# A change to a kernel

A Trainium2 kernel in raw Bass. Each change is traced through the code before it is run; then its result is given, and at the end why.

## The inputs

The reference program's inputs, by name, type and shape:

~~~text
x: float32 [8, 256, 128]
cond_64: float32 [8, 64]
mask_BxS_bf1: bool [8, 256]
L0_cond_g_norm: float32 [128]
L0_cond_Wq: float32 [128, 1024]
L0_cond_Wkv: float32 [128, 128]
L0_cond_q_scale: float32 [64]
L0_cond_k_scale: float32 [64]
L0_cond_null_attn_bias: float32 [16]
L0_cond_w0: float32 [1, 128]
L0_cond_b0: float32 [128]
L0_cond_g0: float32 [128]
L0_cond_w1: float32 [128, 128]
L0_cond_b1: float32 [128]
L0_cond_g1: float32 [128]
L0_cond_w2: float32 [128, 16]
L0_cond_b2: float32 [16]
L0_cond_Wout: float32 [1024, 128]
L0_cond_g_out: float32 [128]
L0_ffn_clip_x: float32 [1]
L0_ffn_clip_down: float32 [1]
L0_ffn_w_gate: float32 [352, 128]
L0_ffn_w_up: float32 [352, 128]
L0_ffn_w_down: float32 [128, 352]
~~~

## The kernel

This version passes the check below. Parts that the changes do not touch are left out, as marked.

~~~python
from contextlib import ExitStack
import concourse.bass as bass
from concourse import mybir
F32 = mybir.dt.float32
F32R = mybir.dt.float32r
BF16 = mybir.dt.bfloat16
I8 = mybir.dt.int8
I32 = mybir.dt.int32
U8 = mybir.dt.uint8
ALU = mybir.AluOpType
ACT = mybir.ActivationFunctionType
AX = mybir.AxisListType
P = 128
B, N, C = 8, 256, 128
H, D = 16, 64
HP = H // 2
I = 352
IT = -(-I // P)
IL = I - (IT - 1) * P
SCALE = 8.0
EPS = 1e-5
QMAX = 127.0
NEG = -1.0e38
KEYS1 = N + 2
KEYS0 = P + 2
KEYS = KEYS1 + KEYS0
BW = N + 1
TABW = N + P - 1
L_EXP, L_RECIP, L_NORM, L_TRANS, L_EVAC, L_VAL, L_OUT = 1, 2, 2, 5, 6, 8, 9
NULLS = [(par, at, w) for par in range(2) for at, w in ((0, 1), (KEYS1 - 1, 2), (KEYS - 1, 1))]
FLUSH = 15
class Step:
    def __init__(self, b, parity, h, kind="loop"):
        self.b, self.parity, self.h, self.kind = b, parity, h, kind
        self.live = kind != "flush"
        self.next = (b + 1, 1 - parity) if kind in ("loop", "first") else None
        self.prev = (b - 1, 1 - parity) if kind != "first" else None
    def head(self, lag):
        h = self.h - lag
        if h >= 0:
            return (self.b * H + h, self.parity, h) if self.live else None
        return ((self.b - 1) * H + h + H, 1 - self.parity, h + H) if self.kind != "first" else None
    def pair(self, lag):
        h = self.h - lag
        return self.b * HP + h // 2 if h >= 0 else (self.b - 1) * HP + (h + H) // 2
def held(eng, sem, value, passed):
    eng.wait_ge(sem, value)
    eng.sem_inc(passed, 1)
def over_batches(eng, step):
    for h in range(H):
        step(Step(0, 0, h, "first"))
    with eng.Fori(0, (B - 2) // 2) as i:
        for h in range(H):
            step(Step(2 * i + 1, 1, h))
        for h in range(H):
            step(Step(2 * i + 2, 0, h))
    for h in range(H):
        step(Step(B - 1, 1, h, "last"))
    for h in range(FLUSH):
        step(Step(B, 0, h, "flush"))
def build(nc, x, cond, mask, g_norm, Wq, Wkv, q_scale, k_scale, null_bias, w0, b0, g0, w1, b1, g1, w2, b2,
          Wout, g_out, clip_x, clip_down, w_gate, w_up, w_down, out):
    table_dram = nc.dram_tensor("relative_table", [H, TABW], F32, kind="Internal")
    with ExitStack() as ctx:
        def sb(name, shape, dt=F32):
            return ctx.enter_context(nc.sbuf_tensor(name, shape, dt))
        def sem(name):
            return ctx.enter_context(nc.semaphore(name))
# ... lines 69 to 71 left out
        X = sb("X", [P, 2 * B, C])
        gcol = sb("gcol", [P, 1])
        wq = sb("wq", [P, H * D])
        wkv = sb("wkv", [P, 2 * D])
        wout = sb("wout", [P, HP, C])
# ... lines 77 to 83 left out
        unull = sb("unull", [H, C])
# ... lines 85 to 138 left out
        oT = sb("oT", [P, 2, HP, N])
        pnT = sb("pnT", [H, N])
        ost = sb("ost", [P, 2, 6])
        omv = sb("omv", [P, 2, 2])
# ... lines 143 to 164 left out
        bank = [ctx.enter_context(nc.psum_tensor(f"bank{i}", [P, 512], F32)) for i in range(8)]
        score_ps, trans_ps = bank[0:2], bank[2:4]
        val_ps, q_ps, qT_ps, misc = bank[4], bank[5], bank[6], bank[7]
        gate_ps, up_ps, down_ps = bank[0:3], bank[3:6], bank[6:8]
        q_ps0 = [bank[i] for i in (5, 2, 3, 4)]
        ld_x0, ld_x, ld_proj, ld_mlp0, ld_mlp, ld_rows, ld_misc, ld_wout, ld_ffn = (sem(n) for n in (
            "ld_x0", "ld_x", "ld_proj", "ld_mlp0", "ld_mlp", "ld_rows", "ld_misc", "ld_wout", "ld_ffn"))
# ... lines 172 to 175 left out
        proj_ready = sem("proj_ready")
# ... lines 177 to 184 left out
        q_done, q_sq, q_n2, q_clamp, q_rq, q_norm, qT_done, qT_hi, qT_lo = (sem(n) for n in (
            "q_done", "q_sq", "q_n2", "q_clamp", "q_rq", "q_norm", "qT_done", "qT_hi", "qT_lo"))
        s_done, scored, exped, inverted, normed = (sem(n) for n in (
            "s_done", "scored", "exped", "inverted", "normed"))
        pT_done, pT_ready, o_done, oT_ready = (sem(n) for n in ("pT_done", "pT_ready", "o_done", "oT_ready"))
        n_done, n_ready, y_done, y_stat, y_aggr, y_eps, y_rstd, y_norm, yT_done, yT_ready, y_max = (sem(n) for n in (
            "n_done", "n_ready", "y_done", "y_stat", "y_aggr", "y_eps", "y_rstd", "y_norm", "yT_done", "yT_ready",
            "y_max"))
# ... lines 193 to 195 left out
        dve_passed, pool_passed = sem("dve_passed"), sem("pool_passed")
# ... lines 197 to 199 left out
        def row(v):
            return v.partition_broadcast(P)
        def col(v):
            return v.rearrange("(p a) -> p a", a=1)
# ... lines 204 to 235 left out
        def _(pool):
# ... lines 237 to 249 left out
            def power(src, dst, n, width, before, clamped, done, eps):
                before()
                if eps:
                    pool.tensor_scalar(src, src, EPS, 1.0, ALU.add, ALU.mult).then_inc(clamped, 1)
                else:
                    pool.tensor_scalar(src, src, 1e-24, None, ALU.max).then_inc(clamped, 1)
                pool.wait_ge(clamped, n + 1)
                pool.tensor_tensor(dst, src, neghalf[:, 0:width], ALU.pow).then_inc(done, 1)
            def x_power(n):
                power(mv[:, :, 1], rstd[:, :], n, 2, lambda: held(pool, x_aggr, 2 * (n + 1), pool_passed), x_eps, x_rstd, True)
            def k_power(n):
                power(kn2[:, :], rk[:, :], n, 2, lambda: held(pool, k_n2, 2 * (n + 1), pool_passed), k_clamp, k_rk, False)
            def q_power(c, q):
                power(qn2[:, q, :], rq[:, q, :], c, 8, lambda: held(pool, q_n2, c + 1, pool_passed), q_clamp, q_rq, False)
            def y_power(m):
                power(omv[:, :, 1], ors[:, :], m, 2, lambda: held(pool, y_aggr, 2 * (m + 1), pool_passed), y_eps, y_rstd, True)
            def mlp_power(layer):
                pool.wait_ge(mlp_v, 3 + 4 * layer)
                power(mmv[:, :, 1], mrs[:, :], 2 * layer, 2, lambda: None, mlp_p, mlp_p, True)
            mlp_power(0)
            x_power(0)
            pool.dma_start(X[:, 2:, :], x_dram[:, 2:, :]).then_inc(ld_x, 16)
            pool.wait_ge(null_v, 1)
            power(kn2[:, 0:1], rk[:, 0:1], 0, 1, lambda: None, null_p, null_p, False)
            mlp_power(1)
            pool.dma_start(wout[:, :, :], Wout.rearrange("(k p) c -> p k c", p=P)).then_inc(ld_wout, 16)
            k_power(0)
            pool.wait_ge(ld_rows, 16 * 2)
            pool.tensor_copy(bias[:, :, 0:1], nb[:, :].unsqueeze(2)).then_inc(w_p, 1)
            for q in range(4):
                q_power(q, q)
            def step(s):
                if s.next:
                    n, _ = s.next
                    if s.h == 1:
                        x_power(n)
                    if s.h == 5:
                        k_power(n)
                    if s.h in (3, 6, 9, 12):
                        q_power(4 * n + s.h // 3 - 1, s.h // 3 - 1)
                if s.prev and s.h == 11:
                    y_power(s.prev[0])
                if head := s.head(L_NORM):
                    g, par, h = head
                    held(pool, inverted, g + 1, pool_passed)
                    for t, cols in ((1, slice(0, N + 1)), (0, slice(KEYS1, KEYS1 + P + 1))):
                        pool.tensor_scalar(prob[:, par, h, cols], prob[:, par, h, cols], rrow[:, par, h, t:t + 1],
                                           1.0, ALU.mult, ALU.mult).then_inc(normed, 1)
            over_batches(pool, step)
            for k in range(2):
# ... lines 300 to 303 left out
        def _(act):
            for dst, src in ((w0b[:, :], row(w0[0])), (b0b[:, :], row(b0)), (g0b[:, :], row(g0)), (w1s[:, :], w1)):
                act.dma_start(dst, src).then_inc(ld_mlp0, 16)
            def xT_evac(n, par):
                act.wait_ge(xT_done, n + 1)
                act.copy(xT[par][:, :], misc[:, 0:N]).then_inc(xT_ready, 1)
                act.copy(xTr[:, :], misc[:, 0:N][:, ::-1]).then_inc(xT_ready, 1)
            def kv_evac(n):
                act.wait_ge(kv_done, n + 1)
                act.copy(kv[:, :, :], misc[:, N:2 * N].rearrange("p (t c) -> p t c", t=2)).then_inc(kv_ready, 1)
            def v_copy(n, par):
                if not isinstance(n, int) or n > 1:
                    act.wait_ge(o_done, HP * (n - 1))
                act.wait_ge(kv_ready, n + 1)
                act.copy(val[par][:, :, :], kv[:, :, D:2 * D]).then_inc(v_ready, 1)
            def kT_evac_hi(n, par):
                act.wait_ge(kT_done, n + 1)
                keysT = misc[:, :].rearrange("p (a k) -> p a k", a=2)
                act.copy(kTh[par][:, :, 1:N + 1], keysT).then_inc(kT_hi, 1)
                act.copy(kTh[par][:, :, KEYS1 + 1:KEYS1 + P + 1], keysT[:, :, P:N]).then_inc(kT_hi, 1)
            def q_square(c, ps):
                act.wait_ge(q_done, c + 1)
                act.wait_ge(q_n2, c) if not isinstance(c, int) or c > 0 else None
                act.activation(sq[:, :, :], ps[:, :].rearrange("p (h d) -> p h d", d=D), ACT.Square).then_inc(q_sq, 1)
            def qT_evac_hi(c, q, par):
                act.wait_ge(qT_done, c + 1)
                act.copy(qTh[par][:, 4 * (q // 2):4 * (q // 2) + 4, P * (q % 2):P * (q % 2) + P],
                         qT_ps[:, :].rearrange("p (k i) -> p k i", k=4)).then_inc(qT_hi, 1)
            def mlp_silu(layer):
                act.wait_ge(mlp_v, 5 + 4 * layer)
                act.activation(hid[:, :, :], hidn[:, :, :], ACT.Silu).then_inc(mlp_a, 1)
                act.wait_ge(mlp_t, 2 * layer + 1)
                act.copy(hidT[:, :], bank[0][:, 0:N]).then_inc(mlp_a, 1)
# ... lines 337 to 342 left out
            for par, at, w in NULLS:
                act.copy(kTh[par][:, :, at:at + w],
                         misc[:, 0:2 * P].rearrange("p (a k) -> p a k", a=2)[:, :, 0:w]).then_inc(null_a, 1)
            q_square(1, q_ps0[1])
            kT_evac_hi(0, 0)
# ... lines 348 to 352 left out
            def ffn_weights(h):
                if h in (8, 9, 10):
                    k = h - 8
                    act.wait_ge(w_t, k + 1)
                    act.copy(wT[:, k, :, :], misc[:, 0:IT * P].rearrange("p (t c) -> p t c", t=IT)).then_inc(w_a, 1)
                if h == 11:
                    act.wait_ge(w_t, 5)
                    act.copy(sdrow[:, :], misc[:, 0:C]).then_inc(w_a, 1)
                    act.copy(unull[:, :], misc[0:H, C:2 * C]).then_inc(w_a, 1)
                if h == 12:
                    act.activation(sig[:, :], clips[:, :], ACT.Exp, scale=-1.0).then_inc(w_a, 1)
            def step(s):
                if head := s.head(L_EXP):
                    g, par, h = head
                    for t, cols in ((1, slice(0, N + 1)), (0, slice(KEYS1, KEYS1 + P + 1))):
                        act.wait_ge(scored, 2 * g + (1 if t else 2))
                        act.activation(prob[:, par, h, cols], score[:, h % 4, cols], ACT.Exp, scale=-1.0,
                                       bias=negmax[:, par, h, t:t + 1],
                                       accum_out=rowsum[:, par, h, t:t + 1]).then_inc(exped, 1)
                if head := s.head(L_EVAC):
                    g, par, h = head
                    act.wait_ge(pT_done, g + 1)
                    pair = s.pair(L_EVAC)
                    if not isinstance(pair, int) or pair > 1:
                        act.wait_ge(o_done, pair - 1)
                    act.copy(pT[:, h % 4, :], trans_ps[h % 2][:, 0:3 * P]).then_inc(pT_ready, 1)
                if s.next:
                    n, par = s.next
                    if s.h == 2:
                        xT_evac(n, par)
                    if s.h == 3:
                        kv_evac(n)
                    if s.h == 6:
                        kT_evac_hi(n, par)
                    if s.h == 9:
                        v_copy(n, par)
                    if s.h in (2, 5, 8, 11):
                        q_square(4 * n + s.h // 3, q_ps)
                    if s.h in (5, 8, 11, 14):
                        q = (s.h - 5) // 3
                        qT_evac_hi(4 * n + q, q, par)
                if s.kind == "first":
                    if s.h in (1, 4):
                        qT_evac_hi(2 + s.h // 4, 2 + s.h // 4, 0)
                    ffn_weights(s.h)
                if s.prev and s.h == 9:
                    m, _ = s.prev
                    act.wait_ge(n_done, m + 1)
                    act.copy(pnT[:, :], misc[0:H, N:2 * N]).then_inc(n_ready, 1)
            over_batches(act, step)
            for k in range(4):
# ... lines 404 to 416 left out
        def _(pe):
            def xT_make(n):
                pe.wait_ge(x_norm, 2 * (n + 1))
                for t in range(2):
                    last = pe.transpose(misc[:, t * P:t * P + P], xn[:, t, :], ident[:, :])
                last.then_inc(xT_done, 1)
            def kv_make(n):
                pe.wait_ge(xT_ready, 2 * (n + 1))
                for t in range(2):
                    last = pe.matmul(misc[:, N + t * P:N + t * P + P], xTr[:, t * P:t * P + P], wkv[:, :],
                                     start=True, stop=True)
                last.then_inc(kv_done, 1)
            def kT_make(n):
                pe.wait_ge(kz_ready, n + 1)
                for a in range(2):
                    for t in range(2):
                        last = pe.transpose(misc[:, a * N + t * P:a * N + t * P + P], kz[:, t, a * P:a * P + P],
                                            ident[:, :])
                last.then_inc(kT_done, 1)
            def q_make(n, q, par, ps):
                c = 4 * n + q
                if not isinstance(c, int) or c >= 4:
                    pe.wait_ge(q_norm, c)
                pe.wait_ge(xT_ready, 2 * n + 1)
                pe.matmul(ps[:, :], xT[par][:, P * (q % 2):P * (q % 2) + P],
                          wq[:, 512 * (q // 2):512 * (q // 2) + 512], start=True, stop=True).then_inc(q_done, 1)
            def qT_make(c):
                pe.wait_ge(q_norm, c + 1)
                if not isinstance(c, int) or c > 0:
                    pe.wait_ge(qT_lo, c)
                for k in range(4):
                    last = pe.transpose(qT_ps[:, k * P:k * P + P], qn[:, 2 * k:2 * k + 2, :].rearrange("p a d -> p (a d)"),
                                        ident[:, :])
                last.then_inc(qT_done, 1)
            def mlp_turn(layer):
                pe.wait_ge(mlp_a, 2 * layer + 1)
                for t in range(2):
                    last = pe.transpose(bank[0][:, t * P:t * P + P], hid[:, t, :], ident[:, :])
                last.then_inc(mlp_t, 1)
                pe.wait_ge(mlp_a, 2 * layer + 2)
            pe.wait_ge(consts, 3)
            pe.wait_ge(ld_mlp0, 16 * 4)
            mlp_turn(0)
            for t in range(2):
                last = pe.matmul(bank[1][:, t * P:t * P + P], hidT[:, t * P:t * P + P], w1s[:, :], start=True, stop=True)
            last.then_inc(mlp_t, 1)
            xT_make(0)
            pe.wait_ge(proj_ready, 1)
            kv_make(0)
            mlp_turn(1)
            pe.wait_ge(ld_mlp, 16 * 4)
            pe.matmul(bank[1][0:H, 0:N], w2s[:, :], hidT[:, :], start=True, stop=True).then_inc(mlp_t, 1)
            pe.wait_ge(proj_ready, 2)
            q_make(0, 0, 0, q_ps0[0])
            q_make(0, 1, 0, q_ps0[1])
            pe.wait_ge(kv_ready, 1)
            pe.wait_ge(null_v, 2)
            for a in range(2):
                last = pe.transpose(misc[:, a * P:a * P + P], kz[:, 0, a * P:a * P + P], ident[:, :])
            last.then_inc(null_t, 1)
            q_make(0, 2, 0, q_ps0[2])
            pe.wait_ge(null_v, 2 + len(NULLS))
            kT_make(0)
            q_make(0, 3, 0, q_ps0[3])
            for q in range(2):
                qT_make(q)
            pe.wait_ge(mask_ready, 3)
            pe.wait_ge(mlp_v, 11)
            def ffn_weights(h):
                if h in (8, 9, 10):
                    k = h - 8
                    pe.wait_ge(w_v, 5 + k)
                    pe.wait_ge(kT_lo, 4)
                    if k:
                        pe.wait_ge(w_a, k)
                    for t in range(IT):
                        last = pe.matmul(misc[:, t * P:t * P + P], wintb[:, k, t, :], identb[:, :],
                                         start=True, stop=True)
                    last.then_inc(w_t, 1)
                if h == 11:
                    pe.wait_ge(w_a, 3)
                    pe.wait_ge(w_v, 10)
                    pe.matmul(misc[:, 0:C], wrow[:, 2, 0, :], ident[:, :], start=True, stop=True).then_inc(w_t, 1)
                    pe.wait_ge(ld_wout, 16)
                    for k in range(HP):
                        last = pe.matmul(misc[0:H, C:2 * C], vnull[:, k, :], wout[:, k, :], start=k == 0,
                                         stop=k == HP - 1)
                    last.then_inc(w_t, 1)
                if h == 15:
                    pe.wait_ge(w_a, 5)
            def step(s):
                if s.live:
                    g = s.b * H + s.h
                    ps = score_ps[s.h % 2]
                    k, a = s.h // 2, s.h % 2
                    if s.h == 0:
                        pe.wait_ge(kT_lo, 2 * (s.b + 1))
                        pe.wait_ge(qT_lo, 2 if s.kind == "first" else 4 * (s.b + 1))
                    if s.h == HP and s.kind == "first":
                        pe.wait_ge(qT_lo, 4)
                    if not isinstance(g, int) or g > 1:
                        pe.wait_ge(scored, 2 * g - 2)
                    pe.matmul(ps[:, 0:KEYS], ones_row[:, :], mrow[:, s.b, :], start=True, stop=True)
                    for t, c0, c1 in ((1, 0, KEYS1), (0, KEYS1, KEYS)):
                        for qq, kk in ((qTh, kTh), (qTh, kTl), (qTl, kTh)):
                            last = pe.matmul(ps[:, c0:c1], qq[s.parity][:, k, t * P:t * P + P],
                                             kk[s.parity][:, a, c0:c1], start=False, stop=qq is qTl,
                                             skip_group_check=True)
                    last.then_inc(s_done, 1)
                if head := s.head(L_TRANS):
                    g, par, h = head
                    pe.wait_ge(normed, 2 * g + 2)
                    if not isinstance(g, int) or g > 1:
                        pe.wait_ge(pT_ready, g - 1)
                    for k, c0 in enumerate((KEYS1 + 1, P + 1, 1)):
                        last = pe.transpose(trans_ps[h % 2][:, k * P:k * P + P], prob[:, par, h, c0:c0 + P], ident[:, :])
                    last.then_inc(pT_done, 1)
                if s.h % 2 and (head := s.head(L_VAL)):
                    g, par, h = head
                    pe.wait_ge(pT_ready, g + 1)
                    if h == 1:
                        pe.wait_ge(v_ready, (s.b if s.h >= L_VAL else s.b - 1) + 1)
                    pair = s.pair(L_VAL)
                    if not isinstance(pair, int) or pair > 0:
                        pe.wait_ge(oT_ready, pair)
                    for blk, c0, c1, i0 in ((1, 0, N, 0), (0, N, N + P, P)):
                        for a in range(2):
                            last = pe.matmul(val_ps[a * D:a * D + D, i0:N], val[par][:, blk, :],
                                             pT[:, (h - 1 + a) % 4, c0:c1], start=blk == 1, stop=blk == 0,
                                             skip_group_check=True)
                    last.then_inc(o_done, 1)
                if s.kind == "first":
                    if s.h in (1, 3):
                        qT_make(2 + s.h // 2)
                    ffn_weights(s.h)
                if s.next:
                    n, par = s.next
                    if s.h == 2:
                        if not isinstance(n, int):
                            pe.wait_ge(yT_ready, n - 1)
                        xT_make(n)
                    if s.h == 3:
                        kv_make(n)
                    if s.h == 6:
                        kT_make(n)
                    if s.h in (2, 5, 8, 11):
                        q_make(n, s.h // 3, par, q_ps)
                    if s.h in (5, 8, 11, 14):
                        qT_make(4 * n + (s.h - 5) // 3)
                if s.prev:
                    m, par = s.prev
                    if s.h == 9:
                        if s.next:
                            pe.wait_ge(kT_lo, 2 * (s.b + 2))
                        else:
                            pe.wait_ge(yT_ready, m + 1)
                        for t, at in ((0, KEYS1), (1, 0)):
                            last = pe.transpose(misc[0:H, N + t * P:N + t * P + P], prob[:, par, :, at], ident[:, :])
                        last.then_inc(n_done, 1)
                    if s.h == 10:
                        pe.wait_ge(n_ready, m + 1)
                        pe.wait_ge(oT_ready, HP * (m + 1))
                        for t in range(2):
                            for k in range(HP):
                                pe.matmul(misc[:, t * P:t * P + P], oT[:, par, k, t * P:t * P + P], wout[:, k, :],
                                          start=k == 0, stop=False)
                            last = pe.matmul(misc[:, t * P:t * P + P], pnT[:, t * P:t * P + P], unull[:, :],
                                             start=False, stop=True)
                        last.then_inc(y_done, 1)
                    if s.h == 13:
                        pe.wait_ge(y_norm, 2 * (m + 1))
                        for t in range(2):
                            last = pe.transpose(misc[:, t * P:t * P + P], yn[:, t, :], ident[:, :])
                        last.then_inc(yT_done, 1)
            over_batches(pe, step)
            for k in range(4):
                pe.wait_ge(xq_ready, k + 1)
                for f in range(IT):
                    n = k * IT + f
                    if k:
                        pe.wait_ge(h_ready, n - IT + 1)
                    pe.matmul(gate_ps[f][:, :], wT[:, 0, f, :], xqb[:, 512 * k:512 * k + 512], start=True, stop=True)
                    pe.matmul(up_ps[f][:, :], wT[:, 1, f, :], xqb[:, 512 * k:512 * k + 512],
                              start=True, stop=True).then_inc(gu_done, 1)
            pe.wait_ge(hq_ready, IT)
            for k in range(4):
# ... lines 603 to 611 left out
        def _(dve):
            def x_stats(n):
                for t in range(2):
                    dve.bn_stats(stat[:, t, :], X[:, 2 * n + t, :]).then_inc(x_stat, 1)
                held(dve, x_stat, 2 * (n + 1), dve_passed)
                for t in range(2):
                    dve.bn_aggr(mv[:, t, :], stat[:, t, :]).then_inc(x_aggr, 1)
            def x_normalise(n):
                dve.wait_ge(x_rstd, n + 1)
                dve.wait_ge(x_aggr, 2 * (n + 1))
                for t in range(2):
                    dve.tensor_scalar(xn[:, t, :], X[:, 2 * n + t, :], mv[:, t, 0:1], rstd[:, t:t + 1],
                                      ALU.subtract, ALU.mult).then_inc(x_norm, 1)
            def k_norm2(n):
                dve.wait_ge(kv_ready, n + 1)
                for t in range(2):
                    dve.tensor_tensor_reduce(ksq[:, t, :], kv[:, t, 0:D], kv[:, t, 0:D], 1.0, 0.0,
                                             ALU.mult, ALU.add, kn2[:, t:t + 1]).then_inc(k_n2, 1)
            def k_scale_out(src, t):
                dst = kz[:, t, :].rearrange("p (a r) -> p a r", r=D)[:, 0::3, :]
                return dve.scalar_tensor_tensor(dst, src.unsqueeze(1).broadcast_to([P, 2, D]), rk[:, t:t + 1],
                                                qks[:, :].unsqueeze(1).broadcast_to([P, 2, D]), ALU.mult, ALU.mult)
            def k_normalise(n):
                dve.wait_ge(k_rk, n + 1)
                for t in range(2):
                    last = k_scale_out(kv[:, t, 0:D], t)
                last.then_inc(kz_ready, 1)
            def kT_evac_lo(n, par):
                dve.wait_ge(kT_hi, 2 * (n + 1))
                keysT = misc[:, :].rearrange("p (a k) -> p a k", a=2)
                for c0, k0, w in ((1, 0, N), (KEYS1 + 1, P, P)):
                    dve.tensor_tensor(kTl[par][:, :, c0:c0 + w], keysT[:, :, k0:k0 + w],
                                      kTh[par][:, :, c0:c0 + w].bitcast(F32), ALU.subtract).then_inc(kT_lo, 1)
            def q_norm2(c, q):
                dve.wait_ge(q_sq, c + 1)
                dve.tensor_reduce(qn2[:, q, :], sq[:, :, :], AX.X, ALU.add).then_inc(q_n2, 1)
            def q_normalise(c, q, ps):
                dve.wait_ge(q_rq, c + 1)
                if not isinstance(c, int) or c > 0:
                    dve.wait_ge(qT_done, c)
                dve.tensor_tensor(qn[:, :, :], ps[:, :].rearrange("p (h d) -> p h d", d=D),
                                  rq[:, q, :].unsqueeze(2).broadcast_to([P, 8, D]), ALU.mult).then_inc(q_norm, 1)
            def qT_evac_lo(c, q, par):
                dve.wait_ge(qT_hi, c + 1)
                dst = (slice(None), slice(4 * (q // 2), 4 * (q // 2) + 4), slice(P * (q % 2), P * (q % 2) + P))
                dve.tensor_tensor(qTl[par][dst], qT_ps[:, :].rearrange("p (k i) -> p k i", k=4),
                                  qTh[par][dst].bitcast(F32), ALU.subtract).then_inc(qT_lo, 1)
            def mlp_norm(k, g):
                layer = k // 4
                dve.wait_ge(mlp_v, k)
                for t in range(2):
                    last = dve.bn_stats(mst[:, t, :], hid[:, t, :])
                last.then_inc(w_v, 1)
                dve.wait_ge(w_v, layer + 1)
                for t in range(2):
                    last = dve.bn_aggr(mmv[:, t, :], mst[:, t, :])
                last.then_inc(mlp_v, 1)
                dve.wait_ge(mlp_p, 2 * layer + 2)
                for t in range(2):
                    last = dve.tensor_scalar(hidn[:, t, :], hid[:, t, :], mmv[:, t, 0:1], mrs[:, t:t + 1],
                                             ALU.subtract, ALU.mult)
                last.then_inc(mlp_v, 1)
                dve.wait_ge(mlp_v, k + 2)
                dve.tensor_tensor(hidn[:, :, :], hidn[:, :, :], g[:, :].unsqueeze(1).broadcast_to([P, 2, C]),
                                  ALU.mult).then_inc(mlp_v, 1)
            dve.wait_ge(iota_done, 1)
            dve.tensor_copy(pos[:, :], pos_i[:, :]).then_inc(mlp_v, 1)
# ... lines 679 to 688 left out
            dve.tensor_scalar(mrow[0:1, :, 1:N + 1], mask_v[:, :, ::-1], 1.0, -NEG, ALU.subtract,
                              ALU.mult).then_inc(mask_ready, 1)
            dve.tensor_scalar(mrow[0:1, :, KEYS1 + 1:KEYS1 + P + 1], mask_v[:, :, ::-1][:, :, P:N], 1.0, -NEG,
                              ALU.subtract, ALU.mult).then_inc(mask_ready, 1)
            dve.wait_ge(ld_x0, 16)
            x_stats(0)
            dve.wait_ge(ld_proj, 16 * 6)
            dve.tensor_scalar(wkv[:, :], wkv[:, :], gcol[:, 0:1], None, ALU.mult).then_inc(proj_ready, 1)
            dve.tensor_tensor_reduce(ksq[:, 0, :], condk[:, :], condk[:, :], 1.0, 0.0, ALU.mult, ALU.add,
                                     kn2[:, 0:1]).then_inc(null_v, 1)
            x_normalise(0)
            dve.wait_ge(mlp_t, 2)
            dve.wait_ge(ld_mlp, 16 * 4)
            dve.tensor_tensor(hid[:, :, :], bank[1][:, 0:N].rearrange("p (t c) -> p t c", t=2),
                              b1b[:, :].unsqueeze(1).broadcast_to([P, 2, C]), ALU.add).then_inc(mlp_v, 1)
            mlp_norm(6, g1b)
            dve.tensor_scalar(wq[:, :], wq[:, :], gcol[:, 0:1], None, ALU.mult).then_inc(proj_ready, 1)
            dve.scalar_tensor_tensor(qks[:, :], qs[:, :], SCALE, ks[:, :], ALU.mult, ALU.mult).then_inc(proj_ready, 1)
            dve.wait_ge(consts, 10)
            dve.tensor_copy(identb[:, :], ident[:, :]).then_inc(mlp_v, 1)
            dve.wait_ge(proj_ready, 3)
            dve.wait_ge(null_p, 2)
            k_scale_out(condk[:, :], 0).then_inc(null_v, 1)
            k_norm2(0)
            q_norm2(0, 0)
            dve.wait_ge(mlp_t, 4)
            dve.tensor_scalar(table[:, P - 1:TABW], bank[1][0:H, 0:N], b2c[:, 0:1], None, ALU.add).then_inc(mlp_v, 1)
            dve.wait_ge(null_a, len(NULLS))
            for par, at, w in NULLS:
                dve.tensor_tensor(kTl[par][:, :, at:at + w],
                                  misc[:, 0:2 * P].rearrange("p (a k) -> p a k", a=2)[:, :, 0:w],
                                  kTh[par][:, :, at:at + w].bitcast(F32), ALU.subtract).then_inc(null_v, 1)
            k_normalise(0)
# ... lines 722 to 730 left out
            def ffn_weights(h):
                if h == 3:
                    dve.wait_ge(ld_ffn, 16 * 7)
                    dve.tensor_reduce(wmax[:, 0:2, :], wrow[:, 0:2, :, :], AX.X, ALU.max,
                                      apply_absolute_value=True).then_inc(w_v, 1)
                if h == 4:
                    dve.tensor_reduce(wmax[:, 2, 0:1], wrow[:, 2, :, :].rearrange("p t c -> p (t c)"), AX.X, ALU.max,
                                      apply_absolute_value=True).then_inc(w_v, 1)
                    dve.wait_ge(w_v, 4)
                    dve.tensor_copy(wmax[:, 2, 1:IT], wmax[:, 2, 0:1].broadcast_to([P, IT - 1])).then_inc(ffn_w, 1)
                    dve.wait_ge(ffn_w, 1)
                    dve.tensor_scalar(wsc[:, :, :], wmax[:, :, :], 1.0 / QMAX, 1e-30, ALU.mult,
                                      ALU.max).then_inc(ffn_w, 1)
                    dve.wait_ge(ffn_w, 2)
                    dve.reciprocal(winv[:, :, :], wsc[:, :, :]).then_inc(ffn_w, 1)
                if h in (5, 6, 7):
                    k = h - 5
                    dve.wait_ge(ffn_w, 3)
                    dve.tensor_tensor(wint[:, k, :, :], wrow[:, k, :, :],
                                      winv[:, k, :].unsqueeze(2).broadcast_to([P, IT, P]), ALU.mult).then_inc(ffn_w, 1)
                    dve.wait_ge(ffn_w, 4 + k)
                    dve.tensor_copy(wintb[:, k, :, :], wint[:, k, :, :]).then_inc(w_v, 1)
                if h == 8:
                    dve.tensor_copy(wrow[:, 2, 0, :], wsc[:, 2, 0:1].broadcast_to([P, P])).then_inc(w_v, 1)
                    dve.wait_ge(ld_misc, 16 * 3)
                    for a in range(2):
                        dst = vnull[a * D:a * D + D, :, :].rearrange("p k h -> p (k h)")[:, a::H + 2]
                        dve.tensor_copy(dst, vcol[a * D:a * D + D, 0:1].broadcast_to([D, HP])).then_inc(w_v, 1)
                if h == 15:
                    dve.wait_ge(w_a, 6)
                    dve.tensor_scalar(sig[:, :], sig[:, :], 1.0, None, ALU.add).then_inc(ffn_w, 1)
                    dve.wait_ge(ffn_w, 7)
                    dve.reciprocal(sig[:, :], sig[:, :]).then_inc(ffn_w, 1)
            dve.wait_ge(w_p, 1)
            def step(s):
                if s.live:
                    g = s.b * H + s.h
                    if s.kind == "first" and s.h % 4 == 0:
                        dve.wait_ge(ld_bias[s.h // 4], 16)
                    held(dve, s_done, g + 1, dve_passed)
                    ps, par, slot = score_ps[s.h % 2], s.parity, s.h % 4
                    for t, c0, w in ((1, 0, N + 1), (0, KEYS1, P + 1)):
                        dve.tensor_tensor_reduce(score[:, slot, c0:c0 + w], ps[:, c0:c0 + w], bias[:, s.h, 0:w],
                                                 -1.0, -3.0 * NEG, ALU.add, ALU.min,
                                                 negmax[:, par, s.h, t:t + 1]).then_inc(scored, 1)
                if head := s.head(L_RECIP):
                    g, par, h = head
                    dve.wait_ge(exped, 2 * g + 2)
                    dve.reciprocal(rrow[:, par, h, :], rowsum[:, par, h, :]).then_inc(inverted, 1)
                if s.h % 2 == 0 and (head := s.head(L_OUT)):
                    g, par, h = head
                    pair = s.pair(L_OUT)
                    dve.wait_ge(o_done, pair + 1)
                    dve.tensor_copy(oT[:, par, h // 2, :], val_ps[:, 0:N]).then_inc(oT_ready, 1)
                if s.next:
                    n, par = s.next
                    if s.h == 0:
                        if s.kind == "first":
                            dve.wait_ge(ld_x, 16)
                        x_stats(n)
                    if s.h == 1:
                        x_normalise(n)
                    if s.h == 4:
                        k_norm2(n)
                    if s.h == 5:
                        k_normalise(n)
                    if s.h == 7:
                        kT_evac_lo(n, par)
                    if s.h in (3, 6, 9, 12):
                        q_norm2(4 * n + s.h // 3 - 1, s.h // 3 - 1)
                    if s.h in (4, 7, 10, 13):
                        q = (s.h - 4) // 3
                        q_normalise(4 * n + q, q, q_ps)
                    if s.h in (6, 9, 12, 15):
                        q = (s.h - 6) // 3
                        qT_evac_lo(4 * n + q, q, par)
                if s.kind == "first":
                    if s.h in (0, 1):
                        q_normalise(2 + s.h, 2 + s.h, q_ps0[2 + s.h])
                    if s.h in (2, 5):
                        q = 2 + s.h // 5
                        qT_evac_lo(q, q, 0)
                    ffn_weights(s.h)
                if s.prev:
                    m, _ = s.prev
                    if s.h == 11:
                        dve.wait_ge(y_done, m + 1)
                        for t in range(2):
                            dve.bn_stats(ost[:, t, :], misc[:, t * P:t * P + P]).then_inc(y_stat, 1)
                        held(dve, y_stat, 2 * (m + 1), dve_passed)
                        for t in range(2):
                            dve.bn_aggr(omv[:, t, :], ost[:, t, :]).then_inc(y_aggr, 1)
                    if s.h == 12:
                        dve.wait_ge(y_rstd, m + 1)
                        for t in range(2):
                            dve.tensor_scalar(yn[:, t, :], misc[:, t * P:t * P + P], omv[:, t, 0:1], ors[:, t:t + 1],
                                              ALU.subtract, ALU.mult).then_inc(y_norm, 1)
                    if s.h == 14:
                        dve.wait_ge(yT_done, m + 1)
                        dve.tensor_scalar(yT[:, bass.ds(m * N, N)], misc[:, 0:N], gout[:, 0:1], None, ALU.mult)\
                           .then_inc(yT_ready, 1)
                        dve.wait_ge(yT_ready, m + 2)
                        dve.tensor_reduce(ymax[:, bass.ds(m, 1)], yT[:, bass.ds(m * N, N)], AX.X, ALU.max,
                                          apply_absolute_value=True).then_inc(y_max, 1)
            over_batches(dve, step)
            def scales(k):
                dve.wait_ge(f_p, k + 1)
                dve.scalar_tensor_tensor(asc[:, k:k + 1], sig[:, k:k + 1], 1.0 / QMAX, gmax[:, k:k + 1], ALU.mult,
                                         ALU.mult).then_inc(f_v, 1)
                dve.wait_ge(f_v, 2 + 4 * k)
                dve.reciprocal(ainv[:, k:k + 1], asc[:, k:k + 1]).then_inc(f_v, 1)
                dve.wait_ge(f_v, 3 + 4 * k)
            def h_absmax(n):
                k, f = n // IT, n % IT
                dve.wait_ge(h_ready, n + 1)
                dve.tensor_reduce(hmax[:, f, k:k + 1], hT[:, f, 512 * k:512 * k + 512], AX.X, ALU.max,
                                  apply_absolute_value=True).then_inc(hmax_ready, 1)
            dve.wait_ge(y_max, B)
            dve.tensor_reduce(amax[:, 0:1], ymax[:, :], AX.X, ALU.max).then_inc(f_v, 1)
            scales(0)
            dve.tensor_scalar(sgu[:, :, :], wsc[:, 0:2, :], asc[:, 0:1], None, ALU.mult).then_inc(f_v, 1)
            for k in range(4):
                cols = slice(512 * k, 512 * k + 512)
                dve.tensor_scalar(xq[:, cols], yT[:, cols], ainv[:, 0:1], None, ALU.mult).then_inc(x8, 1)
            for k in range(4):
                cols = slice(512 * k, 512 * k + 512)
                dve.wait_ge(x8, k + 1)
                dve.tensor_copy(xqb[:, cols], xq[:, cols]).then_inc(xq_ready, 1)
            for k in range(4):
                for f in range(IT):
                    n = k * IT + f
                    dve.wait_ge(gate_ready, n + 1)
                    dve.scalar_tensor_tensor(hT[:, f, 512 * k:512 * k + 512], up_ps[f][:, :], sgu[:, 1, f:f + 1],
                                             gate[:, n % 2, :], ALU.mult, ALU.mult).then_inc(h_ready, 1)
                    if n:
                        h_absmax(n - 1)
# ... lines 867 to 870 left out
            for f in range(IT):
                dve.tensor_scalar(hq[:, f, :], hT[:, f, :], ainv[:, 1:2], None, ALU.mult).then_inc(f_v, 1)
            dve.tensor_scalar(sds[:, :], sdrow[:, :], asc[:, 1:2], None, ALU.mult).then_inc(f_v, 1)
            dve.wait_ge(f_v, 11)
            for k in range(4):
                dve.wait_ge(down_done, k + 1)
                dve.tensor_tensor(res[:, 4 * k:4 * k + 4, :], down_ps[k % 2][:, :].rearrange("p (j c) -> p j c", j=4),
                                  sds[:, :].unsqueeze(1).broadcast_to([P, 4, C]), ALU.mult).then_inc(scaled, 1)
                dve.wait_ge(scaled, k + 1)
                dve.tensor_tensor(res[:, 4 * k:4 * k + 4, :], res[:, 4 * k:4 * k + 4, :], X[:, 4 * k:4 * k + 4, :],
                                  ALU.add).then_inc(res_ready, 1)
_INS = ['x', 'cond_64', 'mask_BxS_bf1', 'L0_cond_g_norm', 'L0_cond_Wq', 'L0_cond_Wkv', 'L0_cond_q_scale',
# ... lines 883 to 885 left out
_OUTS = [((B, N, C), 'float32')]
def kernel(**inputs):
# ... lines 888 to 893 left out
    for name in _INS:
        a = _np.ascontiguousarray(inputs[name])
        arrays[f"in_{name}_dram"] = a
        args.append(nc.dram_tensor(f"in_{name}_dram", a.shape, _mybir.dt.from_np(a.dtype), kind="ExternalInput").ap())
    for i, (shape, dtype) in enumerate(_OUTS):
        dt = _mybir.dt.from_np(_np.dtype(dtype))
        args.append(nc.dram_tensor(f"out_{i}_dram", shape, dt, kind="ExternalOutput").ap())
# ... lines 901 to 905 left out
~~~

## The check

Each version is built for the chip and then run in the instruction-level simulator with its race detector on. The run must end, and the outputs must be finite and agree with the reference within bounds. A version can fail by a data race, a semaphore race, a deadlock, NaN or inf, wrong values, a read of memory that it has not written, or a refusal by the build. The simulator fills memory that was never written with NaN and refuses most reads of bytes that still belong to an earlier tile.

## Change 1, to the kernel above

~~~diff
--- before.py
+++ after.py
@@ -27,8 +27,9 @@
 BW = N + 1
 TABW = N + P - 1
 L_EXP, L_RECIP, L_NORM, L_TRANS, L_EVAC, L_VAL, L_OUT = 1, 2, 2, 5, 6, 8, 9
+Q_NORM2, Q_NORMALISE, Q_TRANS, Q_LOW = 1, 2, 3, 4
 NULLS = [(par, at, w) for par in range(2) for at, w in ((0, 1), (KEYS1 - 1, 2), (KEYS - 1, 1))]
-FLUSH = 15
+FLUSH = 16
 class Step:
     def __init__(self, b, parity, h, kind="loop"):
         self.b, self.parity, self.h, self.kind = b, parity, h, kind
@@ -40,6 +41,13 @@
         if h >= 0:
             return (self.b * H + h, self.parity, h) if self.live else None
         return ((self.b - 1) * H + h + H, 1 - self.parity, h + H) if self.kind != "first" else None
+    def quarter(self, lag):
+        h = self.h - lag
+        if h % 4 != 2 or not (self.next if h >= 0 else self.kind in ("loop", "last")):
+            return None
+        n, parity = self.next if h >= 0 else (self.b, self.parity)
+        q = h % H // 4
+        return 4 * n + q, q, parity
     def pair(self, lag):
         h = self.h - lag
         return self.b * HP + h // 2 if h >= 0 else (self.b - 1) * HP + (h + H) // 2
@@ -281,13 +289,14 @@
             def step(s):
                 if s.next:
                     n, _ = s.next
-                    if s.h == 1:
+                    if s.h == 0:
                         x_power(n)
                     if s.h == 5:
                         k_power(n)
-                    if s.h in (3, 6, 9, 12):
-                        q_power(4 * n + s.h // 3 - 1, s.h // 3 - 1)
-                if s.prev and s.h == 11:
+                if quarter := s.quarter(Q_NORM2):
+                    c, q, _ = quarter
+                    q_power(c, q)
+                if s.prev and s.h == 12:
                     y_power(s.prev[0])
                 if head := s.head(L_NORM):
                     g, par, h = head
@@ -378,7 +387,7 @@
                     act.copy(pT[:, h % 4, :], trans_ps[h % 2][:, 0:3 * P]).then_inc(pT_ready, 1)
                 if s.next:
                     n, par = s.next
-                    if s.h == 2:
+                    if s.h == 1:
                         xT_evac(n, par)
                     if s.h == 3:
                         kv_evac(n)
@@ -386,11 +395,10 @@
                         kT_evac_hi(n, par)
                     if s.h == 9:
                         v_copy(n, par)
-                    if s.h in (2, 5, 8, 11):
-                        q_square(4 * n + s.h // 3, q_ps)
-                    if s.h in (5, 8, 11, 14):
-                        q = (s.h - 5) // 3
-                        qT_evac_hi(4 * n + q, q, par)
+                if quarter := s.quarter(0):
+                    q_square(quarter[0], q_ps)
+                if quarter := s.quarter(Q_TRANS):
+                    qT_evac_hi(*quarter)
                 if s.kind == "first":
                     if s.h in (1, 4):
                         qT_evac_hi(2 + s.h // 4, 2 + s.h // 4, 0)
@@ -463,11 +471,11 @@
             xT_make(0)
             pe.wait_ge(proj_ready, 1)
             kv_make(0)
+            pe.wait_ge(proj_ready, 2)
+            q_make(0, 0, 0, q_ps0[0])
             mlp_turn(1)
             pe.wait_ge(ld_mlp, 16 * 4)
             pe.matmul(bank[1][0:H, 0:N], w2s[:, :], hidT[:, :], start=True, stop=True).then_inc(mlp_t, 1)
-            pe.wait_ge(proj_ready, 2)
-            q_make(0, 0, 0, q_ps0[0])
             q_make(0, 1, 0, q_ps0[1])
             pe.wait_ge(kv_ready, 1)
             pe.wait_ge(null_v, 2)
@@ -511,9 +519,9 @@
                     k, a = s.h // 2, s.h % 2
                     if s.h == 0:
                         pe.wait_ge(kT_lo, 2 * (s.b + 1))
-                        pe.wait_ge(qT_lo, 2 if s.kind == "first" else 4 * (s.b + 1))
-                    if s.h == HP and s.kind == "first":
-                        pe.wait_ge(qT_lo, 4)
+                        pe.wait_ge(qT_lo, 4 * s.b + 2)
+                    if s.h == HP:
+                        pe.wait_ge(qT_lo, 4 * s.b + 4)
                     if not isinstance(g, int) or g > 1:
                         pe.wait_ge(scored, 2 * g - 2)
                     pe.matmul(ps[:, 0:KEYS], ones_row[:, :], mrow[:, s.b, :], start=True, stop=True)
@@ -551,7 +559,7 @@
                     ffn_weights(s.h)
                 if s.next:
                     n, par = s.next
-                    if s.h == 2:
+                    if s.h == 1:
                         if not isinstance(n, int):
                             pe.wait_ge(yT_ready, n - 1)
                         xT_make(n)
@@ -559,10 +567,10 @@
                         kv_make(n)
                     if s.h == 6:
                         kT_make(n)
-                    if s.h in (2, 5, 8, 11):
-                        q_make(n, s.h // 3, par, q_ps)
-                    if s.h in (5, 8, 11, 14):
-                        qT_make(4 * n + (s.h - 5) // 3)
+                    if s.h % 4 == 2:
+                        q_make(n, s.h // 4, par, q_ps)
+                if quarter := s.quarter(Q_TRANS):
+                    qT_make(quarter[0])
                 if s.prev:
                     m, par = s.prev
                     if s.h == 9:
@@ -573,17 +581,17 @@
                         for t, at in ((0, KEYS1), (1, 0)):
                             last = pe.transpose(misc[0:H, N + t * P:N + t * P + P], prob[:, par, :, at], ident[:, :])
                         last.then_inc(n_done, 1)
-                    if s.h == 10:
-                        pe.wait_ge(n_ready, m + 1)
-                        pe.wait_ge(oT_ready, HP * (m + 1))
-                        for t in range(2):
-                            for k in range(HP):
-                                pe.matmul(misc[:, t * P:t * P + P], oT[:, par, k, t * P:t * P + P], wout[:, k, :],
-                                          start=k == 0, stop=False)
-                            last = pe.matmul(misc[:, t * P:t * P + P], pnT[:, t * P:t * P + P], unull[:, :],
-                                             start=False, stop=True)
-                        last.then_inc(y_done, 1)
-                    if s.h == 13:
+                    if s.h in (10, 11):
+                        t = s.h - 10
+                        if t == 0:
+                            pe.wait_ge(n_ready, m + 1)
+                            pe.wait_ge(oT_ready, HP * (m + 1))
+                        for k in range(HP):
+                            pe.matmul(misc[:, t * P:t * P + P], oT[:, par, k, t * P:t * P + P], wout[:, k, :],
+                                      start=k == 0, stop=False)
+                        pe.matmul(misc[:, t * P:t * P + P], pnT[:, t * P:t * P + P], unull[:, :],
+                                  start=False, stop=True).then_inc(y_done, 1)
+                    if s.h == 14:
                         pe.wait_ge(y_norm, 2 * (m + 1))
                         for t in range(2):
                             last = pe.transpose(misc[:, t * P:t * P + P], yn[:, t, :], ident[:, :])
@@ -696,13 +704,13 @@
             dve.tensor_scalar(wkv[:, :], wkv[:, :], gcol[:, 0:1], None, ALU.mult).then_inc(proj_ready, 1)
             dve.tensor_tensor_reduce(ksq[:, 0, :], condk[:, :], condk[:, :], 1.0, 0.0, ALU.mult, ALU.add,
                                      kn2[:, 0:1]).then_inc(null_v, 1)
+            dve.tensor_scalar(wq[:, :], wq[:, :], gcol[:, 0:1], None, ALU.mult).then_inc(proj_ready, 1)
             x_normalise(0)
             dve.wait_ge(mlp_t, 2)
             dve.wait_ge(ld_mlp, 16 * 4)
             dve.tensor_tensor(hid[:, :, :], bank[1][:, 0:N].rearrange("p (t c) -> p t c", t=2),
                               b1b[:, :].unsqueeze(1).broadcast_to([P, 2, C]), ALU.add).then_inc(mlp_v, 1)
             mlp_norm(6, g1b)
-            dve.tensor_scalar(wq[:, :], wq[:, :], gcol[:, 0:1], None, ALU.mult).then_inc(proj_ready, 1)
             dve.scalar_tensor_tensor(qks[:, :], qs[:, :], SCALE, ks[:, :], ALU.mult, ALU.mult).then_inc(proj_ready, 1)
             dve.wait_ge(consts, 10)
             dve.tensor_copy(identb[:, :], ident[:, :]).then_inc(mlp_v, 1)
@@ -763,6 +771,12 @@
                     dve.reciprocal(sig[:, :], sig[:, :]).then_inc(ffn_w, 1)
             dve.wait_ge(w_p, 1)
             def step(s):
+                if s.next and s.h == 0:
+                    if s.kind == "first":
+                        dve.wait_ge(ld_x, 16)
+                    x_stats(s.next[0])
+                if s.next and s.h == 1:
+                    x_normalise(s.next[0])
                 if s.live:
                     g = s.b * H + s.h
                     if s.kind == "first" and s.h % 4 == 0:
@@ -784,26 +798,20 @@
                     dve.tensor_copy(oT[:, par, h // 2, :], val_ps[:, 0:N]).then_inc(oT_ready, 1)
                 if s.next:
                     n, par = s.next
-                    if s.h == 0:
-                        if s.kind == "first":
-                            dve.wait_ge(ld_x, 16)
-                        x_stats(n)
-                    if s.h == 1:
-                        x_normalise(n)
                     if s.h == 4:
                         k_norm2(n)
                     if s.h == 5:
                         k_normalise(n)
                     if s.h == 7:
                         kT_evac_lo(n, par)
-                    if s.h in (3, 6, 9, 12):
-                        q_norm2(4 * n + s.h // 3 - 1, s.h // 3 - 1)
-                    if s.h in (4, 7, 10, 13):
-                        q = (s.h - 4) // 3
-                        q_normalise(4 * n + q, q, q_ps)
-                    if s.h in (6, 9, 12, 15):
-                        q = (s.h - 6) // 3
-                        qT_evac_lo(4 * n + q, q, par)
+                if quarter := s.quarter(Q_NORM2):
+                    c, q, _ = quarter
+                    q_norm2(c, q)
+                if quarter := s.quarter(Q_NORMALISE):
+                    c, q, _ = quarter
+                    q_normalise(c, q, q_ps)
+                if quarter := s.quarter(Q_LOW):
+                    qT_evac_lo(*quarter)
                 if s.kind == "first":
                     if s.h in (0, 1):
                         q_normalise(2 + s.h, 2 + s.h, q_ps0[2 + s.h])
@@ -813,19 +821,19 @@
                     ffn_weights(s.h)
                 if s.prev:
                     m, _ = s.prev
-                    if s.h == 11:
-                        dve.wait_ge(y_done, m + 1)
+                    if s.h == 12:
+                        dve.wait_ge(y_done, 2 * (m + 1))
                         for t in range(2):
                             dve.bn_stats(ost[:, t, :], misc[:, t * P:t * P + P]).then_inc(y_stat, 1)
                         held(dve, y_stat, 2 * (m + 1), dve_passed)
                         for t in range(2):
                             dve.bn_aggr(omv[:, t, :], ost[:, t, :]).then_inc(y_aggr, 1)
-                    if s.h == 12:
+                    if s.h == 13:
                         dve.wait_ge(y_rstd, m + 1)
                         for t in range(2):
                             dve.tensor_scalar(yn[:, t, :], misc[:, t * P:t * P + P], omv[:, t, 0:1], ors[:, t:t + 1],
                                               ALU.subtract, ALU.mult).then_inc(y_norm, 1)
-                    if s.h == 14:
+                    if s.h == 15:
                         dve.wait_ge(yT_done, m + 1)
                         dve.tensor_scalar(yT[:, bass.ds(m * N, N)], misc[:, 0:N], gout[:, 0:1], None, ALU.mult)\
                            .then_inc(yT_ready, 1)
~~~

### Trace

1. Hunks in order.
- Constants: lags `Q_NORM2, Q_NORMALISE, Q_TRANS, Q_LOW = 1, 2, 3, 4`; `FLUSH` 15 to 16.
- `Step.quarter`: new index helper for query quarters.
- Pool: `x_power` from h 1 to 0, `q_power` by quarter, `y_power` from 11 to 12.
- ACT: `xT_evac` from 2 to 1; `q_square` and `qT_evac_hi` by quarter.
- PE prologue: `q_make(0, 0)` and its `proj_ready` wait move before `mlp_turn(1)`; bank 5.
- PE scores: `qT_lo` waits split into 4b+2 at h 0 and 4b+4 at h 8.
- PE loop: `xT_make` at 1, `q_make` at 2, 6, 10, 14, `qT_make` by quarter; y in two halves at 10 and 11 with two `y_done` increments; y transposes at 14; misc (bank 7).
- DVE prologue: the `wq` scaling moves before `x_normalise(0)`.
- DVE loop: `x_stats` and `x_normalise` move to the start of the step; quarter stages; y stages at 12, 13, 15, with `y_done` waited at 2(m+1).

2. `quarter`. Lag 0 fires at h = 2, 6, 10, 14 with q = 0..3 of batch n. Lag 1: 3, 7, 11, 15. Lag 2: 4, 8, 12, then h = 0 of the next batch, where h − lag = −2, −2 % 4 = 2, −2 % 16 // 4 = 3, and the batch is `self.b`, `self.parity`. Lag 3: 5, 9, 13, then 1. Lag 4: 6, 10, 14, then 2. Kind "first" returns None for negative h, so quarters of batch 0 stay with the prologue code. "last" takes only the carried q = 3 of batch 7, parity 1, which matches `next` of step b = 6, parity 0. "flush" returns None. Each stage therefore runs four times per batch 1..7, in order of c. The tuple order (c, q, parity) fits `qT_evac_hi(*quarter)` and `qT_evac_lo(*quarter)`.

3. Do the heads read a quarter before it is written? Quarters 0 and 1 fill pairs 0..3 (`4 * (q // 2)`), which are heads 0..7. Quarters 2 and 3 fill heads 8..15. At h 0 the wait 4b+2 covers both halves of pairs 0..3; for b = 1 that is 6, after c = 4 and 5. At h 8, 4b+4 = 8 needs c = 7, whose low part is written at DVE h 2 of batch 1. `qT_lo` follows `qT_hi`, so `qTh` is covered too. For b = 0 the values are the former 2 and 4. The late q = 3 write goes to heads 8..15 of the current parity, last read in batch b − 2; its `qT_done` comes from PE after those matmuls, and the Trainium skill says matmuls complete in program order. No stale read.

4. Can the carried chain lock? DVE h 0 `q_normalise(4b+3)` waits `q_rq` from Pool h 15, which waits `q_n2` from DVE h 15, which waits `q_sq` from ACT h 14, which waits `q_done` from PE h 14. It also waits `qT_done` ≥ 4b+3, given by PE at h 13. PE h 1 waits `q_norm` from DVE h 0 and `qT_lo` from DVE h 14. ACT h 1 evacuates, DVE h 2 finishes. `q_make(n, 0)` at PE h 2 waits `q_norm` ≥ 4n, reached at DVE h 0; later quarters at 6, 10, 14 wait for normalises at 4, 8, 12. Every edge points backwards.

5. First batch, where old and new schedules meet. DVE h 0 waits `ld_x`, which Pool issued before its loop; then `x_stats(1)`. Pool h 0 runs `x_power(1)`; DVE h 1 starts with `x_normalise(1)`. PE h 1 does `qT_make(2)` (needs `q_norm` 3 from DVE h 0), then `xT_make(1)`. ACT h 1 does `xT_evac(1)` and then `qT_evac_hi(2)`; neither producer waits on that ACT pair. DVE h 1 `q_normalise(3)` needs `qT_done` 3, from PE h 1. PE h 2 `q_make(1, 0)` needs `q_norm` 4 from DVE h 1. PE h 5 `qT_make(4)` needs `qT_lo` 4, from `qT_evac_lo(3)` at DVE h 5, which needs only ACT h 4 and PE h 3, besides the score already issued at h 5. No cycle.

6. Is misc still being read when `xT_make` now writes at h 1? The preceding y transpose result is read at DVE h 15 by `yT`. `dve.wait_ge(yT_ready, m + 2)` follows one increment for m, so the count carries one initial increment, and after batch m it is m+2. At step b, n = b+1 and the latest m is b−2, giving b = n−1: exactly `pe.wait_ge(yT_ready, n - 1)`. In batch 0, `kT_lo` ≥ 2 at PE h 0 closes the prologue use of misc. For batch 1, PE waits `w_a` 5 at h 15 of batch 0. That closes the write, and the bank conflict with it.

7. The split y. t = 0 at h 10 ends with `stop=True` before t = 1 starts at h 11. The Trainium skill's PSUM page says a starting matmul clears bits over the bank, not data, so finished t = 0 sums survive. Between the halves PE writes scores, `trans_ps` and `val_ps`, none in misc. `n_ready` is waited before the first half, so ACT has left the bank. DVE waits 2(m+1) `y_done`, meaning both halves; PE is the only printed incrementer. `pnT` is rewritten at ACT h 9 of the next batch after a later `n_done`; `oT` of this parity is rewritten two batches later. Order holds.

8. Moved y tail: Pool `y_power` at 12 follows `y_aggr` of DVE 12; DVE 13 waits `y_rstd`; PE 14 waits `y_norm`; DVE 15 waits `yT_done`. DVE h 12 waits PE h 11, and PE h 13's `qT_make` needs DVE's h 12 normalise, placed before the y wait. With `FLUSH = 16` the h 15 stage of m = 7 runs, so `y_max` reaches B. Other flush heads at h 15 have lag ≤ 9, so `head` gives None.

9. Moved x stages: `xn` is rewritten at DVE h 1. Its last reader, `xT_make(n-1)`, is behind `kv_ready`, which DVE waited in `k_norm2(n-1)`. `mv` and `stat` are reused a batch later on DVE, with `x_rstd` having closed Pool's use. `xTr` and `xT[par]` at ACT h 1: `kv_done` of n−1 was waited by `kv_evac`, and `xT[par]` readers belong to batch n−2. Clean.

10. Prologue. `proj_ready` now counts `wkv` 1, `wq` 2, `qks` 3; PE's 1 and 2 and DVE's 3 still mean those tensors. `wq` is scaled after the same `ld_proj` wait. `q_make(0, 0)` needs `xT_ready` 1, already implied by `kv_make`, and writes bank 5, while the MLP uses banks 0 and 1. ACT's order for `q_square(0)` is partly left out; the move only makes `q_done` earlier and adds no new wait on ACT to PE.

11. `qn2`, `rq`, `sq`, `qn`: `sq` waits `q_n2` ≥ c, `qn` waits `qT_done` ≥ c. `rq[:, 3]` is overwritten by Pool at h 15 after `q_n2`, while its former reader ran at DVE h 0 and its `qn` was consumed by `qT_done` waits in between. No reuse gap.

12. Weighing: no fault was found. The riskiest access is `xT_make` at h 1 into misc right after the h 15 read, closed by `pe.wait_ge(yT_ready, n - 1)`; next is the carried q = 3, closed by the 4b+4 wait at h 8. The forecast is a pass, with a residue for left-out prologue lines.

Verdict before the run: it passes the check (chance of passing: 87 in 100).

### Result

The version passed the check.

## Why change 1 passed

A near version failed with a data race:

~~~text
PsumBankConflict: PSUM bank conflict (core 0): DVE READ(bank7) and the earlier PE WRITE(bank7) both use PSUM bank 7, partitions 0-31, and nothing orders them: the earlier instruction is PE instruction #426 and engine DVE is only synchronized with PE instructions through #411.
Prior Instruction I-2406 :  PE Matmult out=[dt.float32@bank7_set+128:[[512, 128], [1, 128]]] in=[dt.float32@wout_set+896:[[1024, 128], [1, 128]], dt.float32@oT_set+1920:[[4096, 128], [1, 128]]] start_tensor_calc=False stop_tensor_calc=False tile_size=(128, 128) tile_position=(0, 0) 
[cut]
~~~

From that version to this one:

~~~diff
--- before.py
+++ after.py
@@ -822,10 +822,11 @@
                 if s.prev:
                     m, _ = s.prev
-                    if s.h in (11, 12):
-                        t = s.h - 11
-                        held(dve, y_done, 2 * m + t + 1, dve_passed)
-                        dve.bn_stats(ost[:, t, :], misc[:, t * P:t * P + P]).then_inc(y_stat, 1)
-                        held(dve, y_stat, 2 * m + t + 1, dve_passed)
-                        dve.bn_aggr(omv[:, t, :], ost[:, t, :]).then_inc(y_aggr, 1)
+                    if s.h == 12:
+                        dve.wait_ge(y_done, 2 * (m + 1))
+                        for t in range(2):
+                            dve.bn_stats(ost[:, t, :], misc[:, t * P:t * P + P]).then_inc(y_stat, 1)
+                        held(dve, y_stat, 2 * (m + 1), dve_passed)
+                        for t in range(2):
+                            dve.bn_aggr(omv[:, t, :], ost[:, t, :]).then_inc(y_aggr, 1)
                     if s.h == 13:
                         dve.wait_ge(y_rstd, m + 1)
~~~

The easiest place to break is the split projection. PE now writes `misc[:, t * P:t * P + P]` at step 10 (t = 0) and step 11 (t = 1), with one `y_done` increment each. Both halves lie in bank 7, on the same partitions. DVE reads them at step 12 behind `dve.wait_ge(y_done, 2 * (m + 1))`, so neither read starts before both halves are complete.

The near version read half by half: `if s.h in (11, 12):` with `held(dve, y_done, 2 * m + t + 1, dve_passed)`. For t = 0 that count is 2m + 1, which the first half alone meets. Its message names a DVE read of bank 7 against PE writing `bank7_set+128`. The operands `wout_set+896` and `oT_set+1920` are k = 7 with parity 0, the last `oT` matmul of the t = 1 half. The DVE instruction is not named; it is likely `bn_stats` on t = 0.

The columns are disjoint, but the message objects to the shared bank and partitions. The Trainium skill's PSUM page gives the same rule: two engines must be kept apart by bank and quadrant, not by address. The kernel before the change was protected by one `y_done` after both halves and `dve.wait_ge(y_done, m + 1)`.

The trace in hindsight. The forecast was right. Step 7 decided it: DVE waits for both halves through 2(m+1). It gave the order without saying why waiting for one half would fail although the columns are disjoint; it touches the shared bank only in the clearing of bits and in "ACT has left the bank". Step 12 ranked `xT_make` first and did not list the split `y_done` among the risks. No step's conclusion is found false, but step 5's "needs only" is too narrow: at DVE step 5 `k_normalise(1)` stands before `qT_evac_lo(3)` and waits `k_rk` from Pool, which closes no cycle. Step 6 infers one initial `yT_ready` increment from `dve.wait_ge(yT_ready, m + 2)`; the line that makes it is left out. Step 10 leaves part of ACT's prologue order open. The pass settles both doubts for the simulator; a run on a chip is not run.

To carry over. When a producer's work on one PSUM bank and quadrant is split into halves with a semaphore count each, check that another engine's reader waits for every half there, or that the producer waits for that read before it writes the later half, even when the reader reads only finished columns.
